# A change to a kernel

A Trainium2 kernel in raw Bass. Each change is traced through the code before it is run; then its result is given, and at the end why.

## The inputs

From the reference program:

~~~python
kernel_name = 'mk_xattn_ffn_d1_seqx_r8_694b48'
~~~

The reference program's inputs, by name, type and shape:

~~~text
x: float32 [8, 256, 128]
ctx_2048: float32 [8, 512, 256]
L0_xattn_w_qkv: float32 [384, 128]
L0_xattn_w_proj: float32 [128, 128]
L0_xattn_b_proj: float32 [128]
L0_ffn_conf_w: float32 [8, 128]
L0_ffn_conf_b: float32 [8]
L0_ffn_gate_w: float32 [8, 512, 128]
L0_ffn_up_w: float32 [8, 512, 128]
L0_ffn_down_w: float32 [8, 128, 512]
L0_ffn_wealth: float32 [8]
~~~

## The kernel

This version passes the check below. Parts that the changes do not touch are left out, as marked.

~~~python
from contextlib import ExitStack
import numpy as np
import concourse.bass as bass
from concourse import mybir
F32 = mybir.dt.float32
F32R = mybir.dt.float32r
I32 = mybir.dt.int32
ALU = mybir.AluOpType
ACT = mybir.ActivationFunctionType
AX = mybir.AxisListType
P = 128
B, N, C = 8, 256, 128
NC_ = 512
HEADS, D = 16, 8
QT = N // P
CT = NC_ // P
KT = CT + QT
KEYS = KT * P
TILES = B * QT
G = 4
T = HEADS // G
QUADS = B * T
ROWS = 32
SCALE = float(D) ** -0.5
EPS = 1e-5
E, I = 8, 512
IC = I // P
BANK = 512
def wait_for(engine, sem, value):
    if not isinstance(value, int) or value > 0:
        engine.wait_ge(sem, value)
def layernorm(vec, act, src, dst, stats, aggr, rstd, done):
    stats_in, aggr_in, std_in, rstd_in, norm_out = done
    def vector_stats():
        for i in range(TILES):
            vec.bn_stats(stats[:, i, :], src[:, i, :])\
               .then_inc(stats_in, 1)
        for i in range(TILES):
            vec.wait_ge(stats_in, i + 1)
            vec.bn_aggr(aggr[:, i, :], stats[:, i, :]).then_inc(aggr_in, 1)
    def scalar_std(eps):
        act.wait_ge(aggr_in, TILES)
        act.activation(rstd[:, 0, :], aggr[:, :, 1], ACT.Sqrt, bias=eps, scale=1.0).then_inc(std_in, 1)
    def vector_norm(i, first=False):
        if first:
            vec.wait_ge(std_in, 1)
            vec.reciprocal(rstd[:, 1, :], rstd[:, 0, :]).then_inc(rstd_in, 1)
            vec.wait_ge(rstd_in, 1)
        vec.tensor_scalar(dst[:, i, :], src[:, i, :], aggr[:, i, 0:1], rstd[:, 1, i:i + 1],
                          ALU.subtract, ALU.mult).then_inc(norm_out, 1)
    return vector_stats, scalar_std, vector_norm
XUNITS = 2 * KT
MUNITS = G + G // 2
GROUPS = 6
OWN = NC_
RING = 3
PAIR = G // 2
TILE = P // 2
STEP = 4
MAX_ROW = 3
def attend(nc, m, d):
    with ExitStack() as ctx:
        sem = lambda name: ctx.enter_context(nc.semaphore(name))
        sb = lambda name, shape, dt=F32: ctx.enter_context(nc.sbuf_tensor(name, shape, dt))
        psum = lambda name, banks=1: ctx.enter_context(nc.psum_tensor(name, [P, banks * BANK], F32))
        x_in, w_in, bias_in, proj_in = [sem(f"x_in{i}") for i in range(2)], sem("w_in"), sem("bias_in"), sem("proj_in")
        keysT_in, values_in = [sem(f"keysT_in{i}") for i in range(2)], [sem(f"values_in{i}") for i in range(2)]
        ident_zero, ident_done, const_done = sem("ident_zero"), sem("ident_done"), sem("const_done")
        blocks_zero, rows_const, mask_ready = sem("blocks_zero"), sem("rows_const"), sem("mask_ready")
        values_const, maxes_const = sem("values_const"), sem("maxes_const")
        stats_in, aggr_in, std_in, rstd_in, norm_out = [sem(n) for n in ("ln1_stats", "ln1_aggr", "ln1_std", "ln1_rstd", "ln1_norm")]
        xt_filled, xt_copied = sem("xt_filled"), sem("xt_copied")
        kq_filled, kq_copied = sem("kq_filled"), sem("kq_copied")
        v_filled, v_copied = sem("v_filled"), sem("v_copied")
        ctx_split, own_split, own_first = sem("ctx_split"), sem("own_split"), sem("own_first")
        bias_added = sem("bias_added")
        rows_in, max_in = [sem(f"rows_in{t}") for t in range(T)], [sem(f"max_in{t}") for t in range(T)]
        values_ready = sem("values_ready")
        max_filled, max_done, rowmax_ready, split_max = sem("max_filled"), sem("max_done"), sem("rowmax_ready"), sem("split_max")
        maxT_filled, maxT_copied = sem("maxT_filled"), sem("maxT_copied")
        exp_filled, exp_done = sem("exp_filled"), sem("exp_done")
        pv_filled, pv_copied = sem("pv_filled"), sem("pv_copied")
        out_filled, rsum_ready, out_done = sem("out_filled"), sem("rsum_ready"), sem("out_done")
        attnT_filled, attnT_copied = sem("attnT_filled"), sem("attnT_copied")
        proj_filled, proj_done = sem("proj_filled"), sem("proj_done")
        stats, aggr = sb("ln1_stats_sb", [P, TILES, 6]), sb("ln1_aggr_sb", [P, TILES, 2])
        warm = sb("warm", [P, 2])
        rstd = sb("ln1_rstd_sb", [P, 2, TILES])
        xn, xnT = sb("xn", [P, TILES, C]), sb("xnT", [P, N])
        wqkv, wproj, bias = sb("wqkv", [P, 3 * C]), sb("wproj", [P, C]), sb("bias", [P, C])
        ident_r = sb("ident_r", [P, P], F32R)
        raw = sb("raw", [P, 2, NC_ + 2 * N])
        parts = sb("parts", [P, 2, 2, NC_ + 2 * N], F32R)
        keys = sb("keys", [P, T, KEYS], F32R)
        masked = sb("masked", [P, 2, 2, PAIR, N])
        head_hot, mask = sb("head_hot", [P, HEADS]), sb("mask", [P, PAIR])
        blocks = sb("blocks", [P, T, PAIR, N], F32R)
        ctx_v, own_v = sb("ctx_v_sb", [P, 2, CT, C]), sb("own_v", [P, 2, QT, C])
        value_cols = sb("value_cols", [P, T, KT, G, ROWS])
        max_part, rowmax = sb("max_part", [P, 2, 2, 2, PAIR, QT]), sb("rowmax", [P, 2, G, QT])
        maxes, maxT = sb("maxes", [P, 2, QT, P], F32R), sb("maxT", [2 * G, 2, N], F32R)
        probs = [sb(f"probs{i}", [P, KT, G, N]) for i in range(2)]
        pv_sb, rsum = sb("pv_sb", [P, N]), sb("rsum", [P, 2, QT, G, 1])
        attn, attnT = sb("attn", [P, QT, C]), sb("attnT", [P, QT, P])
        max_ps = [psum(f"max_ps{i}", 2) for i in range(2)]
        ring_ps = [psum(f"ring_ps{i}") for i in range(RING)]
        pv_ps = psum("pv_ps")
        parts_f, keys_f, blocks_f, maxT_f = [a[:].bitcast(F32) for a in (parts, keys, blocks, maxT)]
        FIRST = 2 * QT
        block = ctx.enter_context(nc.Block())
        def steps(step):
            for s in range(-2, QUADS + 2):
                step(s, *divmod(s, T))
        has_scores = lambda s: 0 <= s < QUADS
        turns = [("xT", 0), ("kq", 0), ("v", 0), ("xT", 1)]
        for s in range(-2, QUADS + 2):
            b, r = divmod(s, T)
            later = 0 <= b < B - 2
            turns += [("exp", s * XUNITS + u) for u in range(2) if has_scores(s)]
            turns += [("proj", b - 1)] if r == 1 and b >= 1 else [("kq", b + 2)] if r == 2 and b + 2 < B else []
            turns += [("exp", s * XUNITS + u) for u in range(2, 4) if has_scores(s)]
            turns += [("max", s + 1)] if has_scores(s + 1) else []
            turns += [("exp", s * XUNITS + u) for u in range(4, 8) if has_scores(s)]
            turns += [("out", s - 1)] if 1 <= s <= QUADS else []
            turns += [("exp", s * XUNITS + u) for u in range(8, XUNITS) if has_scores(s)]
            turns += [("attnT", b - 1)] if r == 0 and b >= 1 else [("xT", b + 2)] if r == 1 and later else \
                [("v", b + 2)] if r == 2 and b + 2 < B else []
        turn = {unit: n for n, unit in enumerate(turns)}
        taken = {"exp": (exp_done, 1), "max": (maxT_copied, 1), "out": (out_done, 1), "attnT": (attnT_copied, 1),
                 "proj": (proj_done, 1), "xT": (xt_copied, 1), "kq": (kq_copied, 2), "v": (v_copied, 1)}
        def bank(kind, index):
            return ring_ps[turn[kind, index] % RING]
        def free_bank(pe, kind, index):
            n = turn[kind, index]
            if n >= RING:
                before, count = turns[n - RING]
                sem, parts_each = taken[before]
                pe.wait_ge(sem, parts_each * (count + 1))
            return ring_ps[n % RING]
        def load_keysT(engine, c):
            engine.dma_start(raw[:, c % 2, 0:NC_], d["ctx_kT"][c]).then_inc(keysT_in[c % 2], 16)
        def spread_blocks(engine, q):
            c, t = divmod(q, T)
            for j, part in enumerate((0, 0, 1)):
                engine.dma_start(blocks_f[j::STEP, t], masked[ROWS * t:ROWS * (t + 1), c % 2, part])\
                      .then_inc(rows_in[t], 16)
        def mask_queries(engine, c, part):
            spread = [P, PAIR, N]
            return engine.tensor_tensor(masked[:, c % 2, part],
                                        parts_f[:, c % 2, part, KEYS:KEYS + N].unsqueeze(1).to_broadcast(spread),
                                        mask[:].unsqueeze(2).to_broadcast(spread), ALU.mult)
        rows_spread = lambda q: 16 * (6 + 7 * (q // T))
        @block.sync
        def _(sp):
            def load_values(c):
                sp.dma_start(ctx_v[:, c % 2], d["ctx_v"][c].rearrange("(t p) f -> p t f", p=P)).then_inc(values_in[c % 2], 16)
            def spread_rows(q):
                c, t = divmod(q, T)
                high, rest = parts_f[:, c % 2, 0], parts_f[:, c % 2, 1]
                head = slice(ROWS * t, ROWS * (t + 1))
                for j, part in enumerate((high, rest, high)):
                    sp.dma_start(keys_f[j::STEP, t, :], part[head, 0:KEYS]).then_inc(rows_in[t], 16)
                if q:
                    spread_blocks(sp, q)
                if c:
                    sp.dma_start(blocks_f[MAX_ROW::ROWS, t], blocks_f[MAX_ROW + STEP::ROWS, t])\
                      .then_inc(rows_in[t], 16)
            x_view = d["x"].rearrange("b (t p) c -> p (b t) c", p=P)
# ... lines 169 to 172 left out
            load_values(0)
            sp.dma_start(bias[:], d["b_proj"].rearrange("(a c) -> a c", a=1).to_broadcast([P, C])).then_inc(bias_in, 16)
            sp.dma_start(wproj[:], d["w_projT"]).then_inc(proj_in, 16)
            load_values(1)
# ... lines 177 to 184 left out
            def step(s, b, r):
                if r == 0 and 0 <= b < B - 2:
                    sp.wait_ge(ctx_split, 2 * b + 2)
                    load_keysT(sp, b + 2)
                if r == 1 and 0 <= b < B - 2:
                    sp.wait_ge(values_ready, 2 * T * (b + 1))
                    load_values(b + 2)
                if has_scores(s + 1):
                    sp.wait_ge(maxT_copied, s + 2)
                    q = (s + 1) % T
                    sp.dma_start(blocks_f[MAX_ROW::ROWS, q], maxT_f[:, (s + 1) % 2, :]).then_inc(max_in[q], 16)
                if 4 <= s < 4 + 2 * E:
                    e, (w, src) = (s - 4) % E, ((m.gate, "gateT"), (m.up, "upT"))[(s - 4) // E]
                    sp.dma_start(w[:, e, :], d[src][e]).then_inc(m.gate_up_in, 16)
                if has_scores(s) and s + T < QUADS:
                    c = (s + T) // T
                    sp.wait_ge(ctx_split, 2 * c + 2)
                    sp.wait_ge(own_split, 4 * c)
                    sp.wait_ge(exp_filled, (s + 1) * XUNITS)
                    spread_rows(s + T)
            steps(step)
        @block.gpsimd
        def _(pool):
            heads = lambda ap: ap.rearrange("p k (g d) -> p k g d", d=D)
            def split(done, before, c, cols):
                pool.tensor_copy(parts[:, c % 2, 0, cols], raw[:, c % 2, cols]).then_inc(done, 1)
                pool.wait_ge(done, before + 1)
                pool.tensor_tensor(parts[:, c % 2, 1, cols], raw[:, c % 2, cols], parts[:, c % 2, 0, cols], ALU.subtract)\
                    .then_inc(done, 1)
            def split_context(c):
                pool.wait_ge(keysT_in[c % 2], 16 * (c // 2 + 1))
                if c >= 2:
                    for t in range(T):
                        pool.wait_ge(rows_in[t], rows_spread(T * (c - 2)))
                split(ctx_split, 2 * c, c, slice(0, NC_))
            def split_own(c):
                pool.wait_ge(kq_copied, 2 * c + 2)
                split(own_split, 4 * c - 4, c, slice(OWN, OWN + 2 * N))
                for part in range(2):
                    pool.wait_ge(own_split, 4 * c - 3 + part)
                    mask_queries(pool, c, part).then_inc(own_split, 1)
            def fill_values(q):
                c, t = divmod(q, T)
                cols = slice(G * D * t, G * D * (t + 1))
                if t == 0:
                    pool.wait_ge(values_in[c % 2], 16 * (c // 2 + 1))
                    pool.wait_ge(v_copied, c + 1)
                pool.tensor_copy(value_cols[:, t, 0:CT, :, 0:D], heads(ctx_v[:, c % 2, :, cols])).then_inc(values_ready, 1)
                pool.tensor_copy(value_cols[:, t, CT:KT, :, 0:D], heads(own_v[:, c % 2, :, cols])).then_inc(values_ready, 1)
            def add_bias(c):
                pool.wait_ge(norm_out, QT * (c + 1))
                tiles = m.x[:, QT * c:QT * (c + 1), :]
                pool.tensor_tensor(tiles, tiles, bias[:].unsqueeze(1).to_broadcast([P, QT, C]), ALU.add)\
                    .then_inc(bias_added, 1)
            pool.memset(m.eps[:], EPS).then_inc(const_done, 1)
            pool.memset(m.ident[:], 0.0).then_inc(ident_zero, 1)
            pool.wait_ge(ident_zero, 1)
            pool.affine_select(out=m.ident[:], in_=m.ident[:], compare_op=ALU.not_equal, fill=1.0, base=0,
                               pattern=[[-1, P]], channel_multiplier=1).then_inc(ident_done, 1)
            for t in range(T):
                pool.memset(blocks[:, t].bitcast(F32), 0.0).then_inc(blocks_zero, 1)
            split_context(0)
            pool.wait_ge(ident_done, 1)
            pool.tensor_copy(ident_r[:], m.ident[:]).then_inc(ident_done, 1)
            pool.memset(maxes[:].bitcast(F32), 0.0).then_inc(maxes_const, 1)
            pool.memset(m.ones[:], 1.0)
            pool.memset(value_cols[:, :, :, :, D:D + 1], 1.0).then_inc(values_const, 1)
            pool.memset(value_cols[:, :, :, :, D + 1:ROWS], 0.0).then_inc(values_const, 1)
            split_context(1)
            for q in range(3):
                fill_values(q)
            pool.wait_ge(bias_in, 16)
            pool.wait_ge(mask_ready, 2)
            def step(s, b, r):
                if has_scores(s + 1):
                    par, q = (s + 1) % 2, s + 1
                    slots = maxes[:, par, :, 0:2 * G].rearrange("p q (a h g) -> p a h g q", a=2, h=2)
                    all_max = rowmax[:, par].rearrange("p (a g) q -> p a g q", a=2)
                    pool.wait_ge(rowmax_ready, q + 1)
                    if q == 0:
                        pool.wait_ge(maxes_const, 1)
                    if q >= 2:
                        pool.wait_ge(maxT_filled, q - 1)
                    pool.tensor_copy(slots[:, :, 0], all_max).then_inc(split_max, 1)
                    pool.wait_ge(split_max, 2 * q + 1)
                    pool.tensor_tensor(slots[:, :, 1], all_max, slots[:, :, 0], ALU.subtract).then_inc(split_max, 1)
                if 0 <= s and s + 3 < QUADS:
                    wait_for(pool, pv_filled, s)
                    fill_values(s + 3)
                if r == 3 and b == -1:
                    split_own(1)
                    add_bias(0)
                    add_bias(1)
                if 0 <= b < B - 2:
                    if r == 1:
                        add_bias(b + 2)
                    if r == 2:
                        split_context(b + 2)
                    if r == 3:
                        split_own(b + 2)
            steps(step)
        @block.scalar
        def _(act):
            def deviation(first, last, done):
                act.wait_ge(aggr_in, last)
                act.activation(rstd[:, 0, first:last], aggr[:, first:last, 1], ACT.Sqrt, bias=m.eps[:], scale=1.0)\
                   .then_inc(std_in, 1)
            def copy_xT(c):
                act.wait_ge(xt_filled, c + 1)
                wait_for(act, v_filled, c)
                act.activation(xnT[:], bank("xT", c)[:, 0:N], ACT.Copy).then_inc(xt_copied, 1)
            def copy_keys_queries(c):
                act.wait_ge(kq_filled, c + 1)
                if c == 2:
                    act.wait_ge(own_first, 2)
                if c > 2:
                    act.wait_ge(own_split, 4 * (c - 2))
                act.activation(raw[:, c % 2, OWN:OWN + N], bank("kq", c)[:, 0:N], ACT.Copy).then_inc(kq_copied, 1)
                act.activation(raw[:, c % 2, OWN + N:OWN + 2 * N], bank("kq", c)[:, N:2 * N], ACT.Copy, scale=SCALE)\
                   .then_inc(kq_copied, 1)
            def copy_values(c):
                act.wait_ge(v_filled, c + 1)
                if c >= 2:
                    act.wait_ge(values_ready, 2 * T * (c - 1))
                act.activation(own_v[:, c % 2], bank("v", c)[:, 0:QT * C].rearrange("p (q c) -> p q c", c=C), ACT.Copy)\
                   .then_inc(v_copied, 1)
            load_keysT(act, 0)
            act.wait_ge(const_done, 1)
            act.activation(warm[:, 0:1], m.eps[:], ACT.Sqrt)
            deviation(0, FIRST, 1)
            copy_xT(0)
            copy_keys_queries(0)
            copy_values(0)
            act.wait_ge(blocks_zero, T)
            act.wait_ge(own_first, 4)
            spread_blocks(act, 0)
            copy_xT(1)
            deviation(FIRST, TILES, 2)
            act.activation(warm[:, 1:2], m.eps[:], ACT.Exp)
            def step(s, b, r):
                par = s % 2
                for u in range(XUNITS):
                    if u == 4:
                        if r == 2 and b + 2 < B:
                            copy_keys_queries(b + 2)
                        if 1 <= s <= QUADS:
                            act.wait_ge(pv_filled, s)
                            wait_for(act, out_filled, s - 1)
                            act.activation(pv_sb[:], pv_ps[:, 0:N], ACT.Copy).then_inc(pv_copied, 1)
                        if has_scores(s + 1):
                            act.wait_ge(maxT_filled, s + 2)
                            if s + 1 >= 2:
                                act.wait_ge(max_in[(s - 1) % T], 16 * ((s - 1) // T + 1))
                            act.activation(maxT[:, (s + 1) % 2, :], bank("max", s + 1)[0:2 * G, 0:N].bitcast(F32R), ACT.Copy)\
                               .then_inc(maxT_copied, 1)
                    if has_scores(s):
                        if u == 0:
                            wait_for(act, pv_filled, s - 1)
                        k, a = divmod(u, 2)
                        act.wait_ge(exp_filled, s * XUNITS + u + 1)
                        act.activation(probs[par][:, k, PAIR * a:PAIR * (a + 1)],
                                       bank("exp", s * XUNITS + u)[:].rearrange("p (g n) -> p g n", n=N), ACT.Exp).then_inc(exp_done, 1)
                if r == 0 and b >= 1:
                    act.wait_ge(attnT_filled, b)
                    wait_for(act, proj_filled, b - 1)
                    act.activation(attnT[:], bank("attnT", b - 1)[:, 0:QT * P].rearrange("p (q n) -> p q n", n=P), ACT.Copy)\
                       .then_inc(attnT_copied, 1)
                if r == 1 and 0 <= b < B - 2:
                    copy_xT(b + 2)
                if r == 2 and b + 2 < B:
                    copy_values(b + 2)
            steps(step)
        @block.vector
        def _(vec):
            def statistics(first, last):
                for i in range(first, last):
                    vec.bn_stats(stats[:, i, :], m.x[:, i, :]).then_inc(stats_in, 1)
                for i in range(first, last):
                    vec.wait_ge(stats_in, i + 1)
                    vec.bn_aggr(aggr[:, i, :], stats[:, i, :]).then_inc(aggr_in, 1)
            def inverse(first, last, count):
                vec.wait_ge(std_in, count)
                vec.reciprocal(rstd[:, 1, first:last], rstd[:, 0, first:last]).then_inc(rstd_in, 1)
                vec.wait_ge(rstd_in, count)
            def normalize_x(c):
                for i in range(QT * c, QT * (c + 1)):
                    vec.tensor_scalar(xn[:, i, :], m.x[:, i, :], aggr[:, i, 0:1], rstd[:, 1, i:i + 1],
                                      ALU.subtract, ALU.mult).then_inc(norm_out, 1)
            def reduce_unit(q, w):
                par = q % 2
                vec.wait_ge(max_filled, q * MUNITS + w + 1)
                if w < G:
                    g, i = divmod(w, QT)
                    out, bank = max_part[:, par, 0, :, g, i], max_ps[w % 2][:].rearrange("p (a n) -> p a n", n=NC_)
                else:
                    out, bank = max_part[:, par, 1, :, w - G], max_ps[w % 2][:].rearrange("p (a q n) -> p a q n", a=2, n=N)
                vec.reduce_max(out, bank, axis=AX.X).then_inc(max_done, 1)
            def row_maxima(q):
                par = q % 2
                vec.wait_ge(max_done, q * MUNITS + MUNITS)
                wait_for(vec, split_max, 2 * (q - 1))
                merged = max_part[:, par].rearrange("p k a g q -> p k (a g) q")
                vec.tensor_tensor(rowmax[:, par], merged[:, 0], merged[:, 1], ALU.max)\
                   .then_inc(rowmax_ready, 1)
            def normalize(q):
                t, par = q % T, q % 2
                quad_out = bank("out", q)[:, 0:QT * P].rearrange("p (q g k) -> p q g k", q=QT, g=G)
                vec.wait_ge(out_filled, q + 1)
                vec.reciprocal(rsum[:, par], quad_out[:, :, :, D:D + 1]).then_inc(rsum_ready, 1)
                vec.wait_ge(rsum_ready, q + 1)
                if t == 0:
                    wait_for(vec, attnT_filled, q // T)
                vec.tensor_tensor(attn[:, :, G * D * t:G * D * (t + 1)].rearrange("p q (g k) -> p q g k", g=G),
                                  quad_out[:, :, :, 0:D], rsum[:, par].to_broadcast([P, QT, G, D]), ALU.mult)\
                   .then_inc(out_done, 1)
            vec.memset(keys[:].bitcast(F32), -1.0).then_inc(rows_const, 1)
            vec.wait_ge(x_in[0], 16)
            statistics(0, FIRST)
            inverse(0, FIRST, 1)
            normalize_x(0)
            normalize_x(1)
            vec.wait_ge(x_in[1], 16)
            vec.wait_ge(ident_done, 1)
            vec.tensor_reduce(head_hot[:], m.ident[:].rearrange("p (h d) -> p h d", d=D), axis=AX.X, op=ALU.add)\
               .then_inc(mask_ready, 1)
            vec.wait_ge(mask_ready, 1)
            vec.tensor_reduce(mask[:], head_hot[:].rearrange("p (t g) -> p g t", g=PAIR), axis=AX.X, op=ALU.add)\
               .then_inc(mask_ready, 1)
            statistics(FIRST, FIRST + 4)
            vec.wait_ge(mask_ready, 2)
            own = slice(OWN, OWN + 2 * N)
            vec.wait_ge(kq_copied, 2)
            vec.tensor_copy(parts[:, 0, 0, own], raw[:, 0, own]).then_inc(own_first, 1)
            vec.wait_ge(own_first, 1)
            vec.tensor_tensor(parts[:, 0, 1, own], raw[:, 0, own], parts[:, 0, 0, own], ALU.subtract).then_inc(own_first, 1)
            for part in range(2):
                vec.wait_ge(own_first, part + 1)
                mask_queries(vec, 0, part).then_inc(own_first, 1)
            statistics(FIRST + 4, TILES)
            inverse(FIRST, TILES, 2)
            def step(s, b, r):
                for w in range(MUNITS):
                    if has_scores(s + 2):
                        reduce_unit(s + 2, w)
                    if w == 1 and r == 1 and b >= 1:
                        vec.wait_ge(proj_filled, b)
                        vec.wait_ge(bias_added, b)
                        tiles = m.x[:, QT * (b - 1):QT * b, :]
                        vec.tensor_tensor(tiles, bank("proj", b - 1)[:, 0:QT * C].rearrange("p (q c) -> p q c", c=C), tiles,
                                          ALU.add)\
                           .then_inc(proj_done, 1)
                    if w == 1 and r == 0 and 0 <= b < B - 2:
                        normalize_x(b + 2)
                    if w == 3 and 1 <= s <= QUADS:
                        normalize(s - 1)
                if has_scores(s + 2):
                    row_maxima(s + 2)
            steps(step)
        @block.tensor
        def _(pe):
            def transpose_x(c):
                pe.wait_ge(norm_out, QT * (c + 1))
                ps = free_bank(pe, "xT", c)
                for q in range(QT):
                    mm = pe.transpose(ps[:, q * P:(q + 1) * P], xn[:, QT * c + q, :], m.ident[:])
                mm.then_inc(xt_filled, 1)
            def project_keys_queries(c):
                pe.wait_ge(xt_copied, c + 1)
                ps = free_bank(pe, "kq", c)
                pe.matmul(ps[:, 0:N], wqkv[:, C:2 * C], xnT[:], start=True, stop=True)
                pe.matmul(ps[:, N:2 * N], wqkv[:, 0:C], xnT[:], start=True, stop=True).then_inc(kq_filled, 1)
            def project_values(c):
                ps = free_bank(pe, "v", c)
                for q in range(QT):
                    mm = pe.matmul(ps[:, q * C:(q + 1) * C], xnT[:, q * P:(q + 1) * P], wqkv[:, 2 * C:3 * C],
                                   start=True, stop=True)
                mm.then_inc(v_filled, 1)
            def max_half(q, w, a):
                t, rows = q % T, slice(TILE * a, TILE * (a + 1))
                if w == 0 and a:
                    pe.wait_ge(rows_in[t], rows_spread(q))
                if a:
                    wait_for(pe, max_done, q * MUNITS + w - 1)
                if w < G:
                    g, i = divmod(w, QT)
                    mm = pe.matmul(max_ps[w % 2][:, a * BANK:(a + 1) * BANK], blocks[rows, t, g, i * P:(i + 1) * P],
                                   keys[rows, t, 0:NC_], start=True, stop=True)
                else:
                    for i in range(QT):
                        first = a * BANK + i * N
                        mm = pe.matmul(max_ps[w % 2][:, first:first + N], blocks[rows, t, w - G, i * P:(i + 1) * P],
# ... lines 476 to 478 left out
            def transpose_maxima(q):
                pe.wait_ge(split_max, 2 * q + 2)
                ps = free_bank(pe, "max", q)[:].bitcast(F32R)
                for i in range(QT):
                    mm = pe.transpose(ps[:, i * P:(i + 1) * P], maxes[:, q % 2, i, :], ident_r[:])
                mm.then_inc(maxT_filled, 1)
            def exp_unit(q, u):
                t, (k, a) = q % T, divmod(u, 2)
                rows = slice(TILE * a, TILE * (a + 1))
                if u == 0:
                    pe.wait_ge(max_in[t], 16 * (q // T + 1))
                ps = free_bank(pe, "exp", q * XUNITS + u)
                pe.matmul(ps[:], keys[rows, t, k * P:(k + 1) * P], blocks[rows, t], start=True, stop=True)\
                  .then_inc(exp_filled, 1)
            def pv_tile(q, k):
                t = q % T
                if k == 0:
                    pe.wait_ge(values_ready, 2 * q + 2)
                    wait_for(pe, pv_copied, q)
                pe.wait_ge(exp_done, q * XUNITS + 2 * (k + 1))
                for g in range(G):
                    mm = pe.matmul(pv_ps[ROWS * g:ROWS * (g + 1), 0:N], value_cols[:, t, k, g, :],
                                   probs[q % 2][:, k, g, :], start=(k == 0), stop=(k == KT - 1))
                if k == KT - 1:
                    mm.then_inc(pv_filled, 1)
            def transpose_out(q):
                pe.wait_ge(pv_copied, q + 1)
                ps = free_bank(pe, "out", q)
                for i in range(QT):
                    mm = pe.transpose(ps[:, i * P:(i + 1) * P], pv_sb[:, i * P:(i + 1) * P], m.ident[:])
                mm.then_inc(out_filled, 1)
            def transpose_attention(b):
                pe.wait_ge(out_done, T * (b + 1))
                ps = free_bank(pe, "attnT", b)
                for i in range(QT):
                    mm = pe.transpose(ps[:, i * P:(i + 1) * P], attn[:, i, :], m.ident[:])
                mm.then_inc(attnT_filled, 1)
            def project_out(b):
                pe.wait_ge(attnT_copied, b + 1)
                ps = free_bank(pe, "proj", b)
                for i in range(QT):
                    mm = pe.matmul(ps[:, i * C:(i + 1) * C], attnT[:, i, :], wproj[:], start=True, stop=True)
                mm.then_inc(proj_filled, 1)
            pe.wait_ge(ident_done, 1)
# ... lines 523 to 531 left out
            def step(s, b, r):
                for i in range(GROUPS):
                    if i == 1:
                        if r == 1 and b >= 1:
                            project_out(b - 1)
                        if r == 2 and b + 2 < B:
                            project_keys_queries(b + 2)
                    if i == 2 and has_scores(s + 1):
                        transpose_maxima(s + 1)
                    for a in range(2):
                        if has_scores(s + 2):
                            max_half(s + 2, i, 1 - a)
                        if has_scores(s):
                            exp_unit(s, 2 * i + a)
                    if i == 3 and 1 <= s <= QUADS:
                        transpose_out(s - 1)
                    if i == 5:
                        if r == 0 and b >= 1:
                            transpose_attention(b - 1)
                        if r == 1 and 0 <= b < B - 2:
                            transpose_x(b + 2)
                        if r == 2 and b + 2 < B:
                            project_values(b + 2)
                    if i == 1 and has_scores(s - 1):
                        for k in (4, 5):
                            pv_tile(s - 1, k)
                    if i in (3, 5) and has_scores(s):
                        for k in (i - 3, i - 2):
                            pv_tile(s, k)
            steps(step)
class Memory:
    def __init__(self, nc, ctx):
        sb = lambda name, shape, dt=F32: ctx.enter_context(nc.sbuf_tensor(name, shape, dt))
        self.x = sb("x", [P, TILES, C])
        self.gate, self.up = sb("gate", [P, E, I]), sb("up", [P, E, I])
        self.ones = sb("ones", [P, P])
        self.eps = sb("eps_sb", [P, 1])
        self.ident = sb("ident", [P, P])
        self.gate_up_in = ctx.enter_context(nc.semaphore("gate_up_in"))
def build(nc, d, out):
    with ExitStack() as ctx:
        m = Memory(nc, ctx)
        attend(nc, m, d)
        experts(nc, m, d, out)
SLOTS = (2 * TILES * P + E * (P - 1)) // P
SLOTS_PAD = -(-SLOTS // 4) * 4
PICKS = 2 * TILES * P
VECTOR_SLOTS = 5 * TILES // 4
CHUNKS = 4
def experts(nc, m, d, out):
    with ExitStack() as ctx:
        sem = lambda name: ctx.enter_context(nc.semaphore(name))
        sb = lambda name, shape, dt=F32: ctx.enter_context(nc.sbuf_tensor(name, shape, dt))
        psum = lambda name: ctx.enter_context(nc.psum_tensor(name, [P, BANK], F32))
# ... lines 586 to 608 left out
        h_dram = nc.dram_tensor("h_rows", (TILES * P, C), F32, kind="Internal").ap()
        outs_dram = nc.dram_tensor("pick_outs", (PICKS + SLOTS_PAD * P, C), F32, kind="Internal").ap()
# ... lines 611 to 618 left out
        before = sb("before", [P, P])
# ... lines 620 to 661 left out
        CONSTS = 8
        block = ctx.enter_context(nc.Block())
        def slots(engine, step, last):
            for j in range(8):
                step(*divmod(j, 4))
            with engine.Fori(2, SLOTS_PAD // 4 - 1) as i:
                for r in range(4):
                    step(i, r)
            for r in range(last - (SLOTS_PAD - 4)):
                step(SLOTS_PAD // 4 - 1, r)
        def exists(i, r, shift):
            return not isinstance(i, int) or 0 <= 4 * i + r + shift < SLOTS_PAD
        def hot_slot(engine, k):
            return engine.tensor_scalar(slot_hot[:, k, :], slot_of[:], slot[:, k:k + 1], pick_id[:, k:k + 1],
                                        ALU.is_equal, ALU.mult)
        @block.sync
        def _(sp):
# ... lines 679 to 723 left out
            def load(r):
                pool.indirect_dma_start(x_in[:, r, :], None, h_dram,
                                        bass.IndirectOffsetOnAxis(ap=source_now[:, r:r + 1], axis=0))\
                    .then_inc(x_loaded[r], 16)
            def step(i, r):
                j = 4 * i + r
                before2, before1 = (r - 2) % 4, (r - 1) % 4
                if exists(i, r, 3):
                    pool.wait_ge(xT_filled, j + 1)
                    pool.wait_ge(source_copied, j + 4)
                if exists(i, r, -2):
                    pool.wait_ge(y_copied, j - 1)
                    pool.wait_ge(target_copied, j - 1)
                if exists(i, r, -5):
                    pool.wait_ge(y_stored[before1], (i + (r - 5) // 4 + 1) * 16)
                if exists(i, r, 4):
                    pool.tensor_copy(source_now[:, r:r + 1], source[:, bass.ds(j + 4, 1)]).then_inc(source_copied, 1)
                if exists(i, r, -1):
                    pool.tensor_copy(target_now[:, before1:before1 + 1], target[:, bass.ds(j - 1, 1)])\
                        .then_inc(target_copied, 1)
                if exists(i, r, 3):
                    load((r + 3) % 4)
                if exists(i, r, -2):
                    pool.indirect_dma_start(outs_dram,
                                            bass.IndirectOffsetOnAxis(ap=target_now[:, before2:before2 + 1], axis=0),
                                            y_out[:, before2, :], None).then_inc(y_stored[before2], 16)
# ... lines 750 to 756 left out
        def _(act):
            _, scalar_std, _ = layernorm(None, act, m.x, h, stats, aggr, rstd, ln)
            scalar_std(m.eps[:])
            for k in range(4):
                act.wait_ge(ht_filled, k + 1)
                act.activation(hT[:, k * BANK:(k + 1) * BANK], t_ps[k % 2][:], ACT.Copy).then_inc(ht_copied, 1)
            act.wait_ge(logits_done, 1)
            act.activation(bids[:], z[:], ACT.Sigmoid).then_inc(conf_done, 1)
            act.wait_ge(gap_ready, 2)
            act.activation(weight[:], gap[:], ACT.Sigmoid).then_inc(weights_done, 1)
            def step(i, r):
                j = 4 * i + r
                if exists(i, r, 0):
                    act.wait_ge(gate_filled, j + 1)
                    wait_for(act, act_done, j - 1)
                    act.activation(silu[:, r % 2, :], gate_ps[r % 2][:], ACT.Silu).then_inc(silu_done, 1)
                if exists(i, r, -1):
                    act.wait_ge(actT_filled, j)
                    wait_for(act, y_filled, j - 2)
                    act.activation(hiddenT[:, (r - 1) % 2], at_ps[(r - 1) % 2][:].rearrange("p (c n) -> p c n", n=P),
                                   ACT.Copy).then_inc(actT_copied, 1)
            slots(act, step, SLOTS_PAD + 1)
            n = TILES // CHUNKS
# ... lines 780 to 785 left out
        def _(vec):
# ... lines 787 to 793 left out
            vec.wait_ge(logits_filled, 1)
            over_tiles = lambda ap: ap.unsqueeze(1).to_broadcast([P, TILES, E])
            vec.tensor_tensor(z[:], up_ps[1][:, 0:TILES * E].rearrange("p (t e) -> p t e", e=E),
                              over_tiles(conf_all[:, 0, :]), ALU.add).then_inc(logits_done, 1)
            steps = [0]
            def then(op):
                steps[0] += 1
                op.then_inc(route, 1)
                vec.wait_ge(route, steps[0])
            vec.wait_ge(conf_done, 1)
            then(vec.tensor_tensor(bids[:], bids[:], over_tiles(conf_all[:, 1, :]), ALU.mult))
            pairs = [P, TILES, E, E]
            this, other = bids[:].unsqueeze(3).to_broadcast(pairs), bids[:].unsqueeze(2).to_broadcast(pairs)
            vec.wait_ge(mask_ready, 2)
            vec.wait_ge(const_ready, CONSTS)
            vec.tensor_tensor(pair2[:], other, this, ALU.is_gt)
            then(vec.tensor_tensor(pair[:], other, this, ALU.is_equal))
            then(vec.tensor_tensor(pair[:], pair[:], earlier[:].unsqueeze(1).to_broadcast(pairs), ALU.mult))
            then(vec.tensor_tensor(pair[:], pair[:], pair2[:], ALU.add))
            then(vec.tensor_reduce(rank[:], pair[:], axis=AX.X, op=ALU.add))
# ... lines 814 to 817 left out
            for k in range(2):
                op = vec.tensor_tensor(picked[:, k], top[:, k], bids[:], ALU.mult)
            then(op)
            then(vec.tensor_reduce(best[:, :, :, 0], picked[:], axis=AX.X, op=ALU.add))
# ... lines 822 to 824 left out
            then(vec.tensor_copy(count[:], t_ps[0][:, TILES * E:(TILES + 1) * E]))
            then(vec.tensor_tensor(full[:], count[:].unsqueeze(2).to_broadcast([P, E, TILES]), tile_start[:], ALU.is_gt))
            then(vec.tensor_reduce(tiles_of[:], full[:], axis=AX.X, op=ALU.add))
            then(vec.tensor_tensor(before_e[:], earlier[:], tiles_of[:].unsqueeze(1).to_broadcast([P, E, E]), ALU.mult))
            then(vec.tensor_reduce(first[:], before_e[:], axis=AX.X, op=ALU.add))
            then(vec.scalar_tensor_tensor(place[:], over_tiles(first[:]), float(P),
                                          t_ps[0][:, 0:TILES * E].rearrange("p (t e) -> p t e", e=E),
                                          ALU.mult, ALU.add))
            for k in range(2):
                op = vec.tensor_tensor(picked[:, k], top[:, k], place[:], ALU.mult)
            then(op)
            then(vec.tensor_reduce(row_f[:], picked[:], axis=AX.X, op=ALU.add))
# ... lines 837 to 847 left out
            then(vec.tensor_tensor(end[:], first[:], tiles_of[:], ALU.add))
            then(vec.tensor_tensor(ended[:], slot_index[:], end[0:1].unsqueeze(1).to_broadcast([1, SLOTS_PAD, E]), ALU.is_ge))
            then(vec.tensor_reduce(slot_e[:], ended[:, :, 0:E - 1], axis=AX.X, op=ALU.add))
            vec.tensor_copy(table[:], slot_e[:]).then_inc(table_ready, 1)
            vec.wait_ge(picks_found, 1)
            then(vec.tensor_copy(found[:], gate_ps[0][:, 0:SLOTS_PAD]))
            vec.scalar_tensor_tensor(spare[:], found[:], 0.0, spare_id[:], ALU.is_equal, ALU.mult)
            then(vec.tensor_scalar(second[:], found[:], float(TILES * P) + 0.5, float(TILES * P), ALU.is_gt, ALU.mult))
            vec.scalar_tensor_tensor(target[:], spare[:], -1.0, found[:], ALU.add, ALU.add).then_inc(sources_ready, 1)
            then(vec.tensor_tensor(token[:], found[:], second[:], ALU.subtract))
            vec.tensor_scalar(source[:], token[:], -1.0, 0.0, ALU.add, ALU.max).then_inc(sources_ready, 1)
            def copy_xT(j, r):
                vec.wait_ge(xT_filled, j + 1)
                wait_for(vec, up_filled, j - 1)
                vec.tensor_copy(xT[:, r % 2, :], xT_ps[:, 0:P]).then_inc(xT_copied, 1)
            def step(i, r):
                j = 4 * i + r
                if exists(i, r, 0):
                    vec.wait_ge(silu_done, j + 1)
                    vec.wait_ge(up_filled, j + 1)
                    wait_for(vec, actT_filled, j - 1)
                    vec.tensor_tensor(hidden[:, r % 2, :], up_ps[r % 2][:], silu[:, r % 2, :], ALU.mult)\
                       .then_inc(act_done, 1)
                if exists(i, r, 1):
                    copy_xT(j + 1, r + 1)
                if exists(i, r, -2):
                    vec.wait_ge(y_filled, j - 1)
                    if not isinstance(i, int) or j >= 6:
                        vec.wait_ge(y_stored[(r - 2) % 4], (i if r >= 2 else i - 1) * 16)
                    vec.tensor_copy(y_out[:, (r - 2) % 4, :], y_ps[:, 0:C]).then_inc(y_copied, 1)
            copy_xT(0, 0)
            slots(vec, step, SLOTS_PAD + 2)
            for t in range(TILES):
# ... lines 881 to 884 left out
                for k in range(2):
                    if k:
                        vec.wait_ge(summed, 2 * t + 1)
                    vec.scalar_tensor_tensor(m.x[:, t, :], y_in[:, k, t, :], weight[:, k, t, :], m.x[:, t, :],
                                             ALU.mult, ALU.add).then_inc(summed, 1)
        @block.tensor
        def _(pe):
            def logits(k):
                for i in range(4 * k, 4 * k + 4):
                    mm = pe.matmul(up_ps[1][:, i * E:(i + 1) * E], hT[:, i * P:(i + 1) * P], conf_w[:], start=True, stop=True)
                return mm
# ... lines 896 to 916 left out
            for t in range(TILES):
                n = TILES - t
                mm = pe.matmul(t_ps[0][:, (t + 1) * E:(TILES + 1) * E], ones_r[:],
                               picks[:, t, :].unsqueeze(1).to_broadcast([P, n, E]), start=False, stop=(t == TILES - 1))
            mm.then_inc(place_filled, 1)
            for k in range(2 * TILES):
# ... lines 923 to 934 left out
            def expert(j):
                return pe.value_load(table[0:1, bass.ds(j, 1)], min_val=0, max_val=E - 1)
            def transpose_x(i, r, shift):
                j, r4 = 4 * i + r + shift, (r + shift) % 4
                pe.wait_ge(x_loaded[r4], (i + (r + shift) // 4) * 16 + 16)
                wait_for(pe, xT_copied, j)
                pe.transpose(xT_ps[:, 0:P], x_in[:, r4, :], m.ident[:]).then_inc(xT_filled, 1)
            def step(i, r):
                j = 4 * i + r
                if exists(i, r, 0):
                    e = expert(j)
                    pe.wait_ge(xT_copied, j + 1)
                    wait_for(pe, silu_done, j - 1)
                    pe.matmul(gate_ps[r % 2][:], xT[:, r % 2, :], m.gate[:, bass.ds(e, 1), :].rearrange("p a i -> p (a i)"),
                              start=True, stop=True).then_inc(gate_filled, 1)
                    wait_for(pe, act_done, j - 1)
                    pe.matmul(up_ps[r % 2][:], xT[:, r % 2, :], m.up[:, bass.ds(e, 1), :].rearrange("p a i -> p (a i)"),
                              start=True, stop=True).then_inc(up_filled, 1)
                if exists(i, r, 1):
                    transpose_x(i, r, 1)
                if exists(i, r, -2):
                    e = expert(j - 2)
                    pe.wait_ge(actT_copied, j - 1)
                    wait_for(pe, y_copied, j - 2)
                    for c in range(IC):
                        mm = pe.matmul(y_ps[:, 0:C], hiddenT[:, r % 2, c, :],
                                       down[:, bass.ds(e, 1), c, :].rearrange("p a h -> p (a h)"),
                                       start=(c == 0), stop=(c == IC - 1))
                    mm.then_inc(y_filled, 1)
                if exists(i, r, -1):
                    pe.wait_ge(act_done, j)
                    wait_for(pe, actT_copied, j - 2)
                    for c in range(IC):
                        mm = pe.transpose(at_ps[(r - 1) % 2][:, c * P:(c + 1) * P],
                                          hidden[:, (r - 1) % 2, c * P:(c + 1) * P], m.ident[:])
                    mm.then_inc(actT_filled, 1)
            transpose_x(0, 0, 0)
            slots(pe, step, SLOTS_PAD + 2)
def kernel(x, ctx_2048, L0_xattn_w_qkv, L0_xattn_w_proj, L0_xattn_b_proj, L0_ffn_conf_w, L0_ffn_conf_b,
# ... lines 974 to 985 left out
    d = {k: nc.dram_tensor(f"{k}_dram", a.shape, mybir.dt.from_np(a.dtype), kind="ExternalInput").ap() for k, a in arrays.items()}
    out = nc.dram_tensor("out_dram", (B, N, C), F32, kind="ExternalOutput").ap()
# ... lines 988 to 991 left out
~~~

## The check

Each version is built for the chip and then run in the instruction-level simulator with its race detector on. The run must end, and the outputs must be finite and agree with the reference within bounds. A version can fail by a data race, a semaphore race, a deadlock, NaN or inf, wrong values, a read of memory that it has not written, or a refusal by the build. The simulator fills memory that was never written with NaN and refuses most reads of bytes that still belong to an earlier tile.

## Change 1, to the kernel above

~~~diff
--- before.py
+++ after.py
@@ -80,7 +80,7 @@
         maxT_filled, maxT_copied = sem("maxT_filled"), sem("maxT_copied")
         exp_filled, exp_done = sem("exp_filled"), sem("exp_done")
         pv_filled, pv_copied = sem("pv_filled"), sem("pv_copied")
-        out_filled, rsum_ready, out_done = sem("out_filled"), sem("rsum_ready"), sem("out_done")
+        out_filled, out_copied, out_done = sem("out_filled"), sem("out_copied"), sem("out_done")
         attnT_filled, attnT_copied = sem("attnT_filled"), sem("attnT_copied")
         proj_filled, proj_done = sem("proj_filled"), sem("proj_done")
         stats, aggr = sb("ln1_stats_sb", [P, TILES, 6]), sb("ln1_aggr_sb", [P, TILES, 2])
@@ -100,7 +100,7 @@
         max_part, rowmax = sb("max_part", [P, 2, 2, 2, PAIR, QT]), sb("rowmax", [P, 2, G, QT])
         maxes, maxT = sb("maxes", [P, 2, QT, P], F32R), sb("maxT", [2 * G, 2, N], F32R)
         probs = [sb(f"probs{i}", [P, KT, G, N]) for i in range(2)]
-        pv_sb, rsum = sb("pv_sb", [P, N]), sb("rsum", [P, 2, QT, G, 1])
+        pv_sb, out_sb = sb("pv_sb", [P, N]), sb("out_sb", [P, QT, G, ROWS])
         attn, attnT = sb("attn", [P, QT, C]), sb("attnT", [P, QT, P])
         max_ps = [psum(f"max_ps{i}", 2) for i in range(2)]
         ring_ps = [psum(f"ring_ps{i}") for i in range(RING)]
@@ -126,7 +126,7 @@
             turns += [("attnT", b - 1)] if r == 0 and b >= 1 else [("xT", b + 2)] if r == 1 and later else \
                 [("v", b + 2)] if r == 2 and b + 2 < B else []
         turn = {unit: n for n, unit in enumerate(turns)}
-        taken = {"exp": (exp_done, 1), "max": (maxT_copied, 1), "out": (out_done, 1), "attnT": (attnT_copied, 1),
+        taken = {"exp": (exp_done, 1), "max": (maxT_copied, 1), "out": (out_copied, 1), "attnT": (attnT_copied, 1),
                  "proj": (proj_done, 1), "xT": (xt_copied, 1), "kq": (kq_copied, 2), "v": (v_copied, 1)}
         def bank(kind, index):
             return ring_ps[turn[kind, index] % RING]
@@ -236,6 +236,14 @@
                 tiles = m.x[:, QT * c:QT * (c + 1), :]
                 pool.tensor_tensor(tiles, tiles, bias[:].unsqueeze(1).to_broadcast([P, QT, C]), ALU.add)\
                     .then_inc(bias_added, 1)
+            def normalize(q):
+                t = q % T
+                pool.wait_ge(out_copied, q + 1)
+                if t == 0:
+                    wait_for(pool, attnT_filled, q // T)
+                pool.tensor_tensor(attn[:, :, G * D * t:G * D * (t + 1)].rearrange("p q (g k) -> p q g k", g=G),
+                                   out_sb[:, :, :, 0:D], out_sb[:, :, :, D:D + 1].to_broadcast([P, QT, G, D]), ALU.divide)\
+                    .then_inc(out_done, 1)
             pool.memset(m.eps[:], EPS).then_inc(const_done, 1)
             pool.memset(m.ident[:], 0.0).then_inc(ident_zero, 1)
             pool.wait_ge(ident_zero, 1)
@@ -271,6 +279,8 @@
                 if 0 <= s and s + 3 < QUADS:
                     wait_for(pool, pv_filled, s)
                     fill_values(s + 3)
+                if 1 <= s <= QUADS:
+                    normalize(s - 1)
                 if r == 3 and b == -1:
                     split_own(1)
                     add_bias(0)
@@ -344,6 +354,11 @@
                         act.wait_ge(exp_filled, s * XUNITS + u + 1)
                         act.activation(probs[par][:, k, PAIR * a:PAIR * (a + 1)],
                                        bank("exp", s * XUNITS + u)[:].rearrange("p (g n) -> p g n", n=N), ACT.Exp).then_inc(exp_done, 1)
+                    if u == 7 and 1 <= s <= QUADS:
+                        act.wait_ge(out_filled, s)
+                        wait_for(act, out_done, s - 1)
+                        act.activation(out_sb[:], bank("out", s - 1)[:, 0:QT * P].rearrange("p (q g k) -> p q g k", q=QT, g=G),
+                                       ACT.Copy).then_inc(out_copied, 1)
                 if r == 0 and b >= 1:
                     act.wait_ge(attnT_filled, b)
                     wait_for(act, proj_filled, b - 1)
@@ -386,17 +401,6 @@
                 merged = max_part[:, par].rearrange("p k a g q -> p k (a g) q")
                 vec.tensor_tensor(rowmax[:, par], merged[:, 0], merged[:, 1], ALU.max)\
                    .then_inc(rowmax_ready, 1)
-            def normalize(q):
-                t, par = q % T, q % 2
-                quad_out = bank("out", q)[:, 0:QT * P].rearrange("p (q g k) -> p q g k", q=QT, g=G)
-                vec.wait_ge(out_filled, q + 1)
-                vec.reciprocal(rsum[:, par], quad_out[:, :, :, D:D + 1]).then_inc(rsum_ready, 1)
-                vec.wait_ge(rsum_ready, q + 1)
-                if t == 0:
-                    wait_for(vec, attnT_filled, q // T)
-                vec.tensor_tensor(attn[:, :, G * D * t:G * D * (t + 1)].rearrange("p q (g k) -> p q g k", g=G),
-                                  quad_out[:, :, :, 0:D], rsum[:, par].to_broadcast([P, QT, G, D]), ALU.mult)\
-                   .then_inc(out_done, 1)
             vec.memset(keys[:].bitcast(F32), -1.0).then_inc(rows_const, 1)
             vec.wait_ge(x_in[0], 16)
             statistics(0, FIRST)
@@ -435,8 +439,6 @@
                            .then_inc(proj_done, 1)
                     if w == 1 and r == 0 and 0 <= b < B - 2:
                         normalize_x(b + 2)
-                    if w == 3 and 1 <= s <= QUADS:
-                        normalize(s - 1)
                 if has_scores(s + 2):
                     row_maxima(s + 2)
             steps(step)
~~~

### Trace

1. Hunks in order.
 - Semaphore `rsum_ready` is replaced by `out_copied`.
 - `rsum` (64 bytes per partition) is replaced by `out_sb` [P, 2, 4, 32], 1024 bytes, one buffer.
 - `taken["out"]` now names `out_copied`.
 - Pool gains `normalize(q)`: a divide from `out_sb` into `attn`, incrementing `out_done`.
 - Pool's `step` calls `normalize(s - 1)` after `fill_values`.
 - ScalarE gains, at `u == 7`, a copy of the "out" ring bank into `out_sb`.
 - VectorE loses `normalize` and its call at `w == 3`.

2. Operands. Does Pool touch PSUM? The divide reads `out_sb[:, :, :, 0:D]` and `out_sb[:, :, :, D:D + 1]`, and writes `attn`: all SBUF, all 128 partitions, three free dimensions (2, 4, 8). The Trainium skill's PSUM page bars GpSimd from PSUM; ScalarE, which may read it, does the evacuation. The ACT copy takes fp32 [P, 2, 4, 32] on both sides, 256 columns of one bank. Whether `ALU.divide` is accepted on Pool the Trainium skill does not say. That remains a small open risk.

3. Space. Growth is 960 bytes. The printed attention buffers come to about 141,000 bytes (`probs` 49,152, `parts` 16,384, `keys` and `value_cols` 12,288 each, and so on) and `Memory` to about 42,000.

4. Values. `transpose_out` puts P columns per query tile, and these are 4 groups of 32, so column 32g+k of tile q becomes `out_sb[:, q, g, k]`. Columns 0..7 are the weighted values. Column 8 is the row sum, because `value_cols[..., D:D+1]` holds 1.0. Dividing in0 by in1 equals the old reciprocal and multiply up to rounding. Columns 9..31 are products with zeros; they are written by the transpose, so the wide copy reads nothing unwritten.

5. Does the new bank release let PE overwrite too early? Turns in step s run exp 4..7, out, exp 8..11. With RING 3, exp 10 takes out's bank and waits `out_copied` >= s, since out's index is s-1. The copy for s-1 is the s-th increment. After that nothing else reads the bank, as Pool reads only `out_sb`. At s = QUADS there are no exps, and the following turns look back three places in the same way. The bank is safe.

6. `out_sb` write after read. At s=1, `wait_for(act, out_done, 0)` is skipped and nothing has read the buffer. At s=2 it waits for `out_done` 1, the end of normalize(0). At s=17 it waits for 16, and at s=32 for 31. Each count covers normalize(s-2), the last reader. Read after write: Pool waits `out_copied` >= q+1, the copy for q. The single buffer is closed both ways.

7. `attn`. PE's `transpose_attention(b)` waits `out_done` T*(b+1), now raised by Pool's divide on completion. For reuse, Pool at t == 0 waits `attnT_filled` >= q//T: q=4 needs 1, q=28 needs 7. Columns for t = 0..3 are disjoint. Pool's cores each read `out_sb` on their own partitions, and no Pool instruction consumes a preceding Pool result here. No race is seen.

8. Semaphores. `out_copied` is raised by ScalarE alone, once for each of 32 quads; `out_done` by Pool alone. Waits are on distinct rising counts. No second incrementer exists.

9. Can ScalarE block itself? In step s, at u=4, it copies pv, which lets PE run `transpose_out(s-1)` at i=3. That transpose also needs exp 5 taken (its turn minus three). ScalarE finishes exp 0..7 first; PE issued exp 6 and 7 before the transpose, with exp 6 needing exp 3's bank and exp 7 exp 4's. So the `out_filled` s wait at u=7 is met. PE may run exp 8 and 9 meanwhile and halts at exp 10 until the copy.

10. Can Pool's later position close a cycle? Pool step s first needs `rowmax_ready` s+2, from vector step s-1, and `maxT_filled` s, from PE step s-2. `fill_values(s+3)` needs `pv_filled` s, given at PE step s, i=1. Then `out_copied` s comes at ScalarE u=7. PE's `transpose_maxima(s+1)`, at i=2, needs only the split at the head of Pool step s, before normalize. So PE reaches i=3 and the copy follows. ScalarE's `out_done` s-1 needs Pool step s-1, whose `out_copied` s-1 came a step earlier.

11. Pool's tail now lies after that wait. At s=4b, `transpose_attention(b-1)` at i=5 needs `out_done` 4b: the copy at u=7 of the same step precedes it. At s=4b+2, `split_context(b+2)` needs keys that SP loaded at its step 4b, and rows spread earlier. At s=4b+3, `split_own(b+2)` needs `kq_copied`, from ScalarE step 4b+2, u=4. SP's `own_split` 4(b+1) at its step 4b comes from Pool step 4b-1, and PE needs those rows only at step 4b+2. No wait points forward.

12. What ordering went with the vector block? Vector's `out_filled` wait also ordered it after PE. `max_part` reuse: the pool split for q-2 waits `rowmax_ready`, PE's transpose waits `split_max`, and `max_filled` for q follows in PE order. `rowmax` reuse waits `split_max` 2(q-1). `proj` waits `proj_filled` and `bias_added`. None relied on the removed wait.

13. Part of `max_half` and of the prologue is left out, and neither is touched. The riskiest new access is ScalarE's rewrite of the single `out_sb`, closed by `wait_for(act, out_done, s - 1)`. Only the acceptance of divide on Pool is unproved. The forecast is a pass.

Verdict before the run: it passes the check (chance of passing: 83 in 100).

### Result

The version was refused by the build.

~~~text
AssertionError: tensor_tensor on nc.gpsimd: divide with in0 dt.float32, in1 dt.float32 and out dt.float32 has no Pool-engine datapath: with a floating-point out the Pool engine runs only pow, or add, subtract and mult on floating-point inputs (neuron-cc: NCC_IBIR766 "the Pool engine only supports pow/add/subtract/mult for float TensorTensor", or NCC_IXCG966 / NCC_IXCG083 when in0 is a 32- or 64-bit integer); use nc.vector.tensor_tensor
  line 295, in _: steps(step)
  line 113, in steps: step(s, *divmod(s, T))
  line 283, in step: normalize(s - 1)
  line 244, in normalize: pool.tensor_tensor(attn[:, :, G * D * t:G * D * (t + 1)].rearrange("p q (g k) -> p q g k", g=G),
~~~

## Trying a fix

The build refuses the call in Pool's `normalize`, message line 244, reached from `step` at line 283. The call is `pool.tensor_tensor(attn[...], out_sb[:, :, :, 0:D], ..., ALU.divide)`, and in0, in1 and out are all float32. For a floating-point out the message allows Pool only pow, or add, subtract and mult on floating-point inputs. Step 2 left this point open. The added `ALU.divide` sets it off; the other printed Pool `tensor_tensor` calls use add, subtract or mult. A repair can supply the reciprocal of column D, then multiply on Pool. `vec.reciprocal` was already used for this sum, so VectorE inverts the eight sums per partition in `out_sb`, and the restored `rsum_ready` orders Pool's mult after it. Evacuation on ScalarE and the wide write of `attn` on Pool stay.

~~~diff
--- before.py
+++ after.py
@@ -82,4 +82,5 @@
         pv_filled, pv_copied = sem("pv_filled"), sem("pv_copied")
         out_filled, out_copied, out_done = sem("out_filled"), sem("out_copied"), sem("out_done")
+        rsum_ready = sem("rsum_ready")
         attnT_filled, attnT_copied = sem("attnT_filled"), sem("attnT_copied")
         proj_filled, proj_done = sem("proj_filled"), sem("proj_done")
@@ -240,8 +241,9 @@
                 t = q % T
                 pool.wait_ge(out_copied, q + 1)
+                pool.wait_ge(rsum_ready, q + 1)
                 if t == 0:
                     wait_for(pool, attnT_filled, q // T)
                 pool.tensor_tensor(attn[:, :, G * D * t:G * D * (t + 1)].rearrange("p q (g k) -> p q g k", g=G),
-                                   out_sb[:, :, :, 0:D], out_sb[:, :, :, D:D + 1].to_broadcast([P, QT, G, D]), ALU.divide)\
+                                   out_sb[:, :, :, 0:D], out_sb[:, :, :, D:D + 1].to_broadcast([P, QT, G, D]), ALU.mult)\
                     .then_inc(out_done, 1)
             pool.memset(m.eps[:], EPS).then_inc(const_done, 1)
@@ -440,4 +442,7 @@
                     if w == 1 and r == 0 and 0 <= b < B - 2:
                         normalize_x(b + 2)
+                    if w == 3 and 1 <= s <= QUADS:
+                        vec.wait_ge(out_copied, s)
+                        vec.reciprocal(out_sb[:, :, :, D:D + 1], out_sb[:, :, :, D:D + 1]).then_inc(rsum_ready, 1)
                 if has_scores(s + 2):
                     row_maxima(s + 2)
~~~

Pool now runs only mult. VectorE waits `out_copied` s, and Pool waits `rsum_ready` s; ScalarE's next rewrite waits for Pool's `out_done`, hence also follows the in-place reciprocal. The new risk is a cycle: VectorE pauses after unit 3, while PE needs only units 0 and 1 before exp 7 and the transpose that the copy awaits. `rowmax_ready` s+2 came a step earlier. One semaphore is added and no buffer, so a pass is likely. Chance of passing: 89 in 100.

The patched version passed the check.

The pass confirms that `ALU.mult` is accepted on Pool where the divide was refused, and that the added waits leave no race or deadlock in the simulator; the patched version was not run on a chip. The patch cures the fault. It gives up part of the change: VectorE keeps a small reciprocal and again waits inside its loop, now on `out_copied`. Pool's own `out_copied` wait, which `rsum_ready` already implies, was not tested alone.

## Why change 1 failed

The operation, the dtypes and the engine decide together, and the rule comes from the message: a floating-point `tensor_tensor` on Pool has only a short list of operations, and divide is not on it. `out_sb` and `attn` take the default `F32`, so the call falls under that rule. Before the change, VectorE did this work with `vec.reciprocal` and a multiply, so no Pool divide existed. No ordering is involved.

On a chip. The build refuses this version, so no program exists and nothing reaches a chip.

The trace in hindsight. Step 2 went wrong. It asked the right question and then closed it with "That remains a small open risk." Step 13 repeated "Only the acceptance of divide on Pool is unproved" and still forecast a pass. Calling the risk small had no support. The passing kernel gave a hint: its printed Pool `tensor_tensor` calls use only `ALU.subtract`, `ALU.add` and, through `mask_queries`, `ALU.mult`, and its normalization went through `vec.reciprocal`. That is a warning, not proof.

Step 5 is right that exp 10 takes out's bank, and step 9's "exp 5 taken" is likewise right. Step 9's "exp 6 needing exp 3's bank" is false wherever `has_scores(s + 1)` holds: the "max" turn lies between exp 3 and exp 4, so exp 6 takes the bank of "max" and waits for `maxT_copied`, which ScalarE raises at `u == 4`, before exp 4. The conclusion of that step does not change.

The ordering in steps 5 to 12 had no part in the refusal. The patched version keeps those waits and adds VectorE's, and its pass agrees with their conclusions.

To carry over. When an elementwise operation moves to the Pool engine, check its ALU operation against the dtypes: for a floating-point `tensor_tensor` the message allows only pow, add, subtract and mult, so a divide needs another form.
